# Perceiver block: context cross-attention, causal self-attention, top-two gated low-rank experts

A Trainium2 kernel in Tile, and a series of changes to it. Each change is traced through the code, then its result is given.

For each of 16 batches four generators run: `scores` (layernorm, products with `ctxT`, exponentials), `gather` (weighted sum of `ctx` plus `x`), `project` (queries, keys and values, with a rotation on queries and keys) and `attend` (16 causal heads and the output product, stored to `spill`). At the end `prepare` routes groups of four batches and `experts` applies the gated low-rank weights. Large products run on the tensor engine as three matmuls over a rounded `hi` part and a remainder `lo`, made by `split`. `run` gives every generator step a nominal time, sorts the steps and calls them in that order, which fixes the code order. Tiles share the slots of their tag in `sb`, `const` and `ps`, and Tile inserts the waits between engines and DMAs.

## The inputs

The reference program's inputs, by name, type and shape:

~~~text
x: float32 [16, 128, 512]
ctx_1024: float32 [16, 2048, 512]
L0_attn_Wq_down: float32 [512, 1024]
L0_attn_Wk_down: float32 [512, 1024]
L0_attn_Wv_down: float32 [512, 1024]
L0_attn_Wq_up_c: float32 [64, 16]
L0_attn_Wq_up_e: float32 [64, 16]
L0_attn_Wk_up_c: float32 [64, 16]
L0_attn_Wk_up_e: float32 [64, 16]
L0_attn_Wv_up: float32 [64, 32]
L0_attn_Wc: float32 [512, 512]
L0_ffn_Wr: float32 [8, 512]
L0_ffn_A: float32 [8, 64, 512]
L0_ffn_Bw: float32 [8, 512, 64]
~~~

## The kernel

This version passes the check below.

~~~python
import math
from contextlib import ExitStack
import numpy as np
import concourse.bass as bass
import concourse.tile as tile
from concourse import bacc, mybir
from concourse._compat import with_exitstack
from concourse.bass_utils import run_bass_kernel_spmd
F32 = mybir.dt.float32
F32R = mybir.dt.float32r
AF = mybir.ActivationFunctionType
ALU = mybir.AluOpType
AX = mybir.AxisListType
PSUM = bass.MemoryType.PSUM
DRAM = bass.MemoryType.DRAM
P = 128
B, S, V, D = 16, 128, 2048, 512
H, L, DH = 16, 64, 32
DE = DH // 2
E, R = 8, 64
KC = D // P
VC = V // 512
HC = H // 4
GB = 4
EPS = 1e-5
SCALE = 1.0 / math.sqrt(DH)
NEG = -1e30
C_ID, C_MASK, C_COS, C_SIN, C_RANK = 0, 128, 256, 272, 288
C_N = 296
POOL_T = (3, 7)
POOL_N = (3, 7)
AHEAD = 2
def constants():
    c = np.zeros((P, C_N), np.float32)
    c[:, C_ID : C_ID + P] = np.eye(P)
    c[:, C_MASK : C_MASK + P] = np.where(np.tril(np.ones((S, S), bool)), 0.0, NEG)
    inv = (1.0 / np.float32(10000.0) ** (np.arange(0, DE, 2, dtype=np.float32) / DE)).astype(np.float32)
    freqs = np.arange(S, dtype=np.float32)[:, None] * inv[None, :]
    emb = np.concatenate((freqs, freqs), axis=-1)
    c[:, C_COS : C_COS + DE] = np.cos(emb)
    c[:, C_SIN : C_SIN + DE] = np.sin(emb) * np.tile(np.array([-1.0, 1.0], np.float32), DE // 2)
    c[:, C_RANK : C_RANK + E] = np.arange(E, 0, -1)
    return c
class Split:
    def __init__(self, hi, lo):
        self.hi, self.lo = hi, lo
    def __getitem__(self, at):
        return Split(self.hi[at], self.lo[at])
    def flat(self, pattern):
        return Split(self.hi.rearrange(pattern), self.lo.rearrange(pattern))
@with_exitstack
def perceiver_block(ctx: ExitStack, tc: tile.TileContext, io: dict, out: bass.AP):
    nc = tc.nc
    const = ctx.enter_context(tc.tile_pool(name="const", bufs=1))
    sb = ctx.enter_context(tc.tile_pool(name="sb", bufs=1))
    ps = ctx.enter_context(tc.tile_pool(name="ps", bufs=1, space=PSUM))
    dram = ctx.enter_context(tc.tile_pool(name="dram", bufs=1, space=DRAM))
    BUFS = {
        "stage": 4, "ctx_hi": 5, "ctx_lo": 5, "sc": 2,
        "pT_hi": 2, "pT_lo": 2, "x": 2, "h": 1, "h1": 1, "hT_hi": 1, "hT_lo": 1, "hT1_hi": 1, "hT1_lo": 1, "x1": 3, "f2k": 2, "vv": 2,
        "qk": 1, "qT_hi": 1, "qT_lo": 1, "att": 3, "aT": 2,
    }
    def new(tag, shape, name, dt=F32):
        return sb.tile(shape, dt, tag=tag, name=name, bufs=BUFS.get(tag, 2))
    PBUFS = {
        "sc": 2, "trB": 1, "av": 1, "tr": 2, "acc": 2}
    def bank(tag, name):
        return ps.tile([P, 512], F32, tag=tag, name=name, bufs=PBUFS[tag])
    def new_split(tag, shape, name):
        return Split(
            new(f"{tag}_hi", shape, f"{name}_hi", F32R), new(f"{tag}_lo", shape, f"{name}_lo", F32R)
        )
    def split(dst, src, low=None):
        nc.scalar.copy(dst.hi, src)
        (low or nc.vector).tensor_tensor(dst.lo, src, dst.hi.bitcast(F32), ALU.subtract)
    def product(acc, a, b, start, stop):
        nc.tensor.matmul(acc, a.hi, b.hi, start=start, stop=False)
        nc.tensor.matmul(acc, a.hi, b.lo, start=False, stop=False)
        nc.tensor.matmul(acc, a.lo, b.hi, start=False, stop=stop)
    cst = const.tile([P, C_N], F32, name="cst")
    nc.sync.dma_start(cst, io["consts"])
    ident = cst[:, C_ID : C_ID + P]
    mask = cst[:, C_MASK : C_MASK + S]
    mhalf = const.tile([P, 1], F32, name="mhalf")
    nc.gpsimd.memset(mhalf, -0.5)
    kb = Split(
        const.tile([P, HC, 4, S], F32R, name="kb_hi"), const.tile([P, HC, 4, S], F32R, name="kb_lo")
    )
    nc.gpsimd.memset(kb.hi.bitcast(F32), 0.0)
    nc.gpsimd.memset(kb.lo.bitcast(F32), 0.0)
    spill = dram.tile([B, S, D], F32, name="spill")
    rest_of = dram.tile([B, S, D], F32, name="rest_of")
    w_r = const.tile([P, KC, E], F32, name="w_r")
    nc.gpsimd.dma_start(w_r, io["WrT"].rearrange("(c p) n -> p c n", p=P))
    def small(n, tag, name, parts=P):
        return new(tag, [parts, n], name)
    def layernorm(src, name, tag="h"):
        stats = small(6, "stats", f"st_{name}")
        nc.vector.bn_stats(stats, src)
        mv = small(2, "mv", f"mv_{name}")
        nc.vector.bn_aggr(mv, stats)
        rstd = small(1, "rstd", f"rs_{name}")
        nc.gpsimd.tensor_scalar_add(rstd, mv[:, 1:2], EPS)
        nc.gpsimd.tensor_tensor(rstd, rstd, mhalf, ALU.pow)
        h = new(tag, [P, D], f"h_{name}")
        nc.vector.tensor_scalar(h, src, mv[:, 0:1], rstd, ALU.subtract, ALU.mult)
        return h
    def turned(src, name, at=0, tag="tr"):
        tr = bank(tag, f"tr_{name}")
        for c in range(4):
            nc.tensor.transpose(
                tr[:, c * P : (c + 1) * P], src[:, at + c * P : at + (c + 1) * P], ident
            )
        return tr
    def blocks(tr):
        return tr.rearrange("p (c t) -> p c t", c=4)
    w = {}
    def load_weights():
        for n in "qkvc":
            w[n] = Split(
                const.tile([P, KC, D], F32R, name=f"w_{n}_hi", tag=f"w_{n}_hi", bufs=1),
                const.tile([P, KC, D], F32R, name=f"w_{n}_lo", tag=f"w_{n}_lo", bufs=1),
            ) if n != "c" else None
        ups = {}
        for n in "qkv":
            up = ups[n] = const.tile([P, 2 * DH], F32, name=f"up_{n}")
            nc.gpsimd.memset(up, 0.0)
            for j in range(2):
                rows, at = slice(j * L, (j + 1) * L), j * DH
                if n == "v":
                    nc.gpsimd.dma_start(up[rows, at : at + DH], io["Wv_up"])
                else:
                    nc.gpsimd.dma_start(up[rows, at : at + DE], io[f"W{n}_up_c"])
                    nc.gpsimd.dma_start(up[rows, at + DE : at + DH], io[f"W{n}_up_e"])
        for n in "qkv":
            down = []
            for g, part in enumerate(("hi", "lo")):
                t = const.tile([P, 4, D], F32, tag=f"w_c_{part}", name=f"down_{n}_{g}", bufs=1)
                nc.sync.dma_start(
                    t, io[f"W{n}_downT"][g * 512 : (g + 1) * 512].rearrange("(a p) c -> p a c", p=P)
                )
                down.append(t)
            yield
            for c in range(KC):
                fold = bank("acc", f"fold_{n}_{c}")
                for pair in range(H // 2):
                    nc.tensor.matmul(
                        fold[:, pair * 2 * DH : (pair + 1) * 2 * DH],
                        down[pair // 4][:, pair % 4, c * P : (c + 1) * P],
                        ups[n],
                        start=True,
                        stop=True,
                    )
                split(w[n][:, c, :], fold)
                yield
        w["c"] = Split(
            const.tile([P, KC, D], F32R, name="w_c_hi", tag="w_c_hi", bufs=1),
            const.tile([P, KC, D], F32R, name="w_c_lo", tag="w_c_lo", bufs=1),
        )
        for i in range(2):
            t = new("stage", [P, 2, D], f"wc_{i}")
            nc.sync.dma_start(t, io["Wc"].rearrange("(c p) n -> p c n", p=P)[:, 2 * i : 2 * i + 2])
            split(w["c"][:, 2 * i : 2 * i + 2, :], t)
        yield
    class Stream:
        def __init__(self, tag, source, pool_parts):
            self.tag, self.source, self.pool_parts = tag, source, pool_parts
            self.ready, self.n = {}, 0
        def get(self, k):
            while self.n < min(k + 1 + AHEAD, 2 * VC * B):
                i = self.n
                t = new("stage", [P, 2, 512], f"{self.tag}_st_{i}")
                nc.sync.dma_start(t, self.source(*divmod(i, 2 * VC)))
                s = new_split("ctx", [P, 2, 512], f"{self.tag}_{i}")
                split(s, t, nc.gpsimd if i % (2 * VC) in self.pool_parts else None)
                self.ready[i] = s
                self.n += 1
            return self.ready.pop(k)
    def source_T(b, i):
        v, half = divmod(i, 2)
        return io["ctxT"][b, half * 256 : (half + 1) * 256, v * 512 : (v + 1) * 512].rearrange(
            "(c p) n -> p c n", p=P
        )
    def source_N(b, i):
        return io["ctx"][b, i * 256 : (i + 1) * 256].rearrange("(j p) d -> p j d", p=P)
    stream_T = Stream("ctxT", source_T, POOL_T)
    stream_N = Stream("ctx", source_N, POOL_N)
    state, tokens, heads = {}, {}, {}
    def scores(b):
        x = new("x", [P, D], f"x_{b}")
        nc.sync.dma_start(x, io["x"][b])
        h = layernorm(x, f"1_{b}", "h1")
        yield
        hT = new_split("hT1", [P, KC, S], f"hT1_{b}")
        split(hT, blocks(turned(h, f"1_{b}", 0, "trB")))
        yield
        sc = []
        mx = small(VC, "mx", f"mx_{b}")
        for v in range(VC):
            acc = bank("sc", f"psc_{b}_{v}")
            if v % 2 == 0:
                sc.append(new("sc", [P, 1024], f"sc_{b}_{v}"))
            for half in range(2):
                ct = stream_T.get((b * VC + v) * 2 + half)
                for j in range(2):
                    c = 2 * half + j
                    product(acc, hT[:, c, :], ct[:, j, :], c == 0, c == KC - 1)
                if half == 1:
                    nc.vector.tensor_scalar(
                        sc[-1][:, v % 2 * 512 : (v % 2 + 1) * 512], acc, 1.0, None, ALU.mult, ALU.max,
                        accum_out=mx[:, v : v + 1],
                    )
                yield
        nm = small(1, "nm", f"nm_{b}")
        nc.vector.tensor_reduce(nm, mx, AX.X, ALU.max, negate=True)
        parts = small(2, "parts", f"parts_{b}")
        for i in range(2):
            nc.scalar.activation(sc[i], sc[i], AF.Exp, bias=nm, accum_out=parts[:, i : i + 1])
        den = small(1, "den", f"den_{b}")
        nc.gpsimd.tensor_tensor(den, parts[:, :1], parts[:, 1:], ALU.add)
        rden = small(1, "rden", f"rden_{b}")
        nc.vector.reciprocal(rden, den)
        state[b] = (sc, rden)
        yield
    def gather(b):
        sc, rden = state.pop(b)
        def turn(v):
            pT = new_split("pT", [P, 4, P], f"pT_{b}_{v}")
            split(pT, blocks(turned(sc[v // 2], f"p_{b}_{v}", v % 2 * 512, "trB")))
            return pT
        acc = bank("av", f"av_{b}")
        ahead = turn(0)
        yield
        for v in range(VC):
            now = ahead
            if v == VC - 1:
                x = new("x", [P, D], f"xx_{b}")
                nc.sync.dma_start(x, io["x"][b])
            for half in range(2):
                ct = stream_N.get((b * VC + v) * 2 + half)
                for j in range(2):
                    n = 2 * half + j
                    product(
                        acc, now[:, n, :], ct[:, j, :],
                        v == 0 and n == 0, v == VC - 1 and n == 3,
                    )
                if half == 0 and v + 1 < VC:
                    ahead = turn(v + 1)
                yield
        x1 = new("x1", [P, D], f"x1_{b}")
        nc.vector.scalar_tensor_tensor(x1, acc, rden, x, ALU.mult, ALU.add)
        tokens[b] = x1
        yield
    def project(b):
        x1 = tokens.pop(b)
        h = layernorm(x1, f"2_{b}")
        hT = new_split("hT", [P, KC, S], f"hT2_{b}")
        yield
        split(hT, blocks(turned(h, f"2_{b}")))
        yield
        qk = new("qk", [P, 2, D], f"qk_{b}")
        vv = new("vv", [P, D], f"vv_{b}")
        for i, n in enumerate("qkv"):
            acc = bank("acc", f"{n}_{b}")
            for c in range(KC):
                product(acc, hT[:, c, :], w[n][:, c, :], c == 0, c == KC - 1)
                if c == 1:
                    yield
            nc.scalar.copy(vv if n == "v" else qk[:, i, :], acc)
            if n == "k":
                e = qk.rearrange("p i (h f) -> p (i h) f", f=DH)[:, :, DE:]
                rot = new("f2k", [P, 2 * H, DE], f"rot_{b}")
                for odd in range(2):
                    nc.gpsimd.tensor_tensor(
                        rot[:, :, odd::2],
                        e[:, :, 1 - odd :: 2],
                        cst[:, None, C_SIN + odd : C_SIN + DE : 2].to_broadcast([P, 2 * H, DE // 2]),
                        ALU.mult,
                    )
                nc.vector.tensor_tensor(
                    e, e, cst[:, None, C_COS : C_COS + DE].to_broadcast([P, 2 * H, DE]), ALU.mult
                )
                nc.vector.tensor_tensor(e, e, rot, ALU.add)
            yield
        qT = new_split("qT", [P, HC, S], f"qT_{b}")
        split(qT, blocks(turned(qk[:, 0, :], f"q_{b}")))
        kT = blocks(turned(qk[:, 1, :], f"k_{b}"))
        for j in range(4):
            rows = slice(j * DH, (j + 1) * DH)
            split(kb[rows, :, j, :], kT[rows])
        heads[b] = (x1, qT, vv)
        yield
    def attend(b):
        x1, qT, vv = heads.pop(b)
        nmx = small(H, "nmx", f"nmx_{b}")
        sm = small(H, "sm", f"sm_{b}")
        rsm = small(H, "rsm", f"rsm_{b}")
        atts = []
        for c in range(HC):
            acc = bank("acc", f"pss_{b}_{c}")
            product(acc, qT[:, c, :], kb[:, c].flat("p h t -> p (h t)"), True, True)
            att = new("att", [P, 4, S], f"att_{b}_{c}")
            hs = slice(4 * c, 4 * c + 4)
            for i in range(4):
                nc.vector.tensor_tensor_reduce(
                    att[:, i, :], acc[:, i * S : (i + 1) * S], mask, 1.0, -3e38, ALU.add, ALU.max,
                    accum_out=nmx[:, 4 * c + i : 4 * c + i + 1],
                )
            nc.vector.tensor_scalar_mul(nmx[:, hs], nmx[:, hs], -SCALE)
            for i in range(4):
                at = 4 * c + i
                nc.scalar.activation(
                    att[:, i, :], att[:, i, :], AF.Exp,
                    bias=nmx[:, at : at + 1], scale=SCALE, accum_out=sm[:, at : at + 1],
                )
            nc.vector.reciprocal(rsm[:, hs], sm[:, hs])
            nc.gpsimd.tensor_tensor(
                att, att, rsm[:, hs, None].to_broadcast([P, 4, S]), ALU.mult
            )
            atts.append(att)
            yield
        acc = bank("acc", f"y_{b}")
        for c in range(HC):
            aT = new("aT", [P, 4, S], f"aT_{b}_{c}")
            nc.scalar.copy(
                aT, blocks(turned(atts[c].rearrange("p h t -> p (h t)"), f"a_{b}_{c}"))
            )
            for j in range(4):
                at = c * P + j * DH
                nc.tensor.matmul(
                    acc[j * DH : (j + 1) * DH, c * P : (c + 1) * P],
                    vv[:, at : at + DH], aT[:, j, :], start=True, stop=True,
                )
            yield
        yT = new_split("hT", [P, HC, S], f"yT_{b}")
        split(yT, blocks(acc))
        acc = bank("acc", f"o_{b}")
        yield
        for c in range(HC):
            product(acc, yT[:, c, :], w["c"][:, c, :], c == 0, c == HC - 1)
        x2 = new("f2k", [P, D], f"x2_{b}")
        nc.vector.tensor_tensor(x2, acc, x1, ALU.add)
        nc.gpsimd.dma_start(spill[b], x2)
        yield
    def load_experts():
        for n, key in (("a", "AT"), ("b", "BT")):
            w[n] = []
            for i in range(2):
                t = new("stage", [P, 2, D], f"w{n}_{i}")
                nc.sync.dma_start(t, io[key].rearrange("(c p) n -> p c n", p=P)[:, 2 * i : 2 * i + 2])
                s = new_split("ctx", [P, 2, D], f"w_{n}_{i}")
                split(s, t)
                w[n].append(s)
        yield
    def prepare(b0):
        shape = [P, KC, GB, S]
        n = "kq"[b0 // GB % 2]
        hT = Split(
            const.tile(shape, F32R, tag=f"w_{n}_hi", name=f"hT3_hi_{b0}", bufs=1),
            const.tile(shape, F32R, tag=f"w_{n}_lo", name=f"hT3_lo_{b0}", bufs=1),
        )
        first = small(KC * GB, "first", f"first_{b0}")
        for g in range(GB):
            x2 = new("x", [P, D], f"x3_{b0}_{g}")
            nc.sync.dma_start(x2, spill[b0 + g])
            h = layernorm(x2, f"3_{b0}_{g}", "h1")
            r = new("hT1_hi", [P, D], f"res_{b0}_{g}")
            nc.gpsimd.tensor_tensor(r, x2, h, ALU.add)
            nc.sync.dma_start(rest_of[b0 + g], r)
            split(hT[:, :, g, :], blocks(turned(h, f"3_{b0}_{g}", 0, "trB")))
            yield
        first = first.rearrange("p (c g) -> p c g", c=KC)
        nc.gpsimd.tensor_tensor(
            first, hT.hi[:, :, :, 0].bitcast(F32), hT.lo[:, :, :, 0].bitcast(F32), ALU.add
        )
        lg = bank("av", f"lg_{b0}")
        for c in range(KC):
            nc.tensor.matmul(
                lg[:GB, :E], first[:, c, :], w_r[:, c, :], start=(c == 0), stop=(c == KC - 1)
            )
        def tiny(n, tag):
            return sb.tile([GB, n], F32, tag=f"g_{tag}", name=f"g_{tag}_{b0}", bufs=1)
        rank = cst[:GB, C_RANK : C_RANK + E]
        z = tiny(E, "z")
        nc.vector.tensor_copy(z, lg[:GB, :E])
        top, best = [], []
        for n in range(2):
            m, key, k, one = tiny(1, f"m{n}"), tiny(E, f"key{n}"), tiny(1, f"k{n}"), tiny(E, f"one{n}")
            nc.vector.tensor_reduce(m, z, AX.X, ALU.max)
            nc.vector.scalar_tensor_tensor(key, z, m, rank, ALU.is_equal, ALU.mult)
            nc.vector.tensor_reduce(k, key, AX.X, ALU.max)
            nc.vector.tensor_scalar(one, rank, k, None, ALU.is_equal)
            top.append(m)
            best.append(one)
            if n == 0:
                rest = tiny(E, "rest")
                nc.vector.scalar_tensor_tensor(rest, one, -3e38, z, ALU.mult, ALU.add)
                z = rest
        nm, ex, dn = tiny(1, "nm"), tiny(1, "ex"), tiny(1, "dn")
        nc.vector.tensor_scalar_mul(nm, top[0], -1.0)
        nc.scalar.activation(ex, top[1], AF.Exp, bias=nm)
        nc.vector.tensor_scalar_add(dn, ex, 1.0)
        nc.vector.reciprocal(dn, dn)
        gate = tiny(E, "gate")
        nc.vector.scalar_tensor_tensor(gate, best[1], ex, best[0], ALU.mult, ALU.add)
        wide = new("hT1_lo", [GB, E, R], f"wide_{b0}")
        nc.vector.tensor_scalar(wide, gate[:, :, None].to_broadcast([GB, E, R]), dn, None, ALU.mult)
        yield
        gp = bank("av", f"gp_{b0}")
        for m in range(KC):
            nc.tensor.matmul(
                gp[:, m * GB : (m + 1) * GB],
                wide.rearrange("b e r -> b (e r)")[:, m * P : (m + 1) * P],
                ident[:GB, :GB],
                start=True,
                stop=True,
            )
        gT = small(KC * GB, "gT", f"gT_{b0}")
        nc.vector.tensor_copy(gT, gp[:, : KC * GB])
        group[b0] = (hT, gT)
        yield
    def experts(b0):
        hT, gT = group.pop(b0)
        mid = []
        for m in range(KC):
            if m % 2 == 0:
                pair = Split(
                    new("stage", [P, 2, GB, S], f"mid_hi_{b0}_{m}", F32R),
                    new("stage", [P, 2, GB, S], f"mid_lo_{b0}_{m}", F32R),
                )
            acc = bank("sc", f"mid_{b0}_{m}")
            for c in range(KC):
                product(
                    acc,
                    w["a"][c // 2][:, c % 2, m * P : (m + 1) * P],
                    hT[:, c].flat("p g t -> p (g t)"),
                    c == 0,
                    c == KC - 1,
                )
            gated = new("pT_lo", [P, GB, S], f"gated_{b0}_{m}")
            nc.vector.tensor_tensor(
                gated,
                acc.rearrange("p (g t) -> p g t", g=GB),
                gT[:, m * GB : (m + 1) * GB, None].to_broadcast([P, GB, S]),
                ALU.mult,
            )
            split(pair[:, m % 2], gated)
            mid.append(pair[:, m % 2])
            yield
        for g in range(GB):
            acc = bank("sc", f"ffn_{b0}_{g}")
            for m in range(KC):
                product(acc, mid[m][:, g, :], w["b"][m // 2][:, m % 2, :], m == 0, m == KC - 1)
            res = new("pT_hi", [P, D], f"back_{b0}_{g}")
            nc.sync.dma_start(res, rest_of[b0 + g])
            o = new("vv", [P, D], f"out_{b0}_{g}")
            nc.vector.tensor_tensor(o, acc, res, ALU.add)
            nc.gpsimd.dma_start(out[b0 + g], o)
            yield
    def run(jobs):
        steps = []
        for n, (g, count, start, end) in enumerate(jobs):
            steps += [(start + (k + 0.5) / count * (end - start), n, g) for k in range(count)]
            steps.append((end, n, g))
        for _, _, g in sorted(steps, key=lambda s: s[:2]):
            next(g, None)
        for g, *_ in jobs:
            for _ in g:
                raise AssertionError("a job has more steps than it said")
    group = {}
    folding = load_weights()
    jobs = [(folding, 16, 0.0, 1.6)]
    for b in range(B):
        jobs += [
            (scores(b), 11, b - 0.25, b + 1.0),
            (gather(b), 10, b + 1.1, b + 2.15),
            (project(b), 9, b + 2.25, b + 3.0),
            (attend(b), 10, b + 3.1, b + 4.0),
        ]
    t = B + 1.2
    jobs.append((load_experts(), 1, t, t))
    for n in range(B // GB):
        jobs.append((prepare(n * GB), 7, t, t + 0.4))
        t = max(t + 0.4, B + 1.5)
        jobs.append((experts(n * GB), 9, t, t + 0.5))
        t += 0.1 if n + 2 < B // GB else 1.0
    run(jobs)
def kernel(**inputs):
    def laid(a):
        return np.ascontiguousarray(a)
    p = {k.removeprefix("L0_attn_").removeprefix("L0_ffn_"): np.asarray(v) for k, v in inputs.items()}
    arrays = {
        "x": laid(p["x"]),
        "ctx": laid(p["ctx_1024"]),
        "ctxT": laid(p["ctx_1024"].transpose(0, 2, 1)),
        "Wq_downT": laid(p["Wq_down"].T),
        "Wk_downT": laid(p["Wk_down"].T),
        "Wv_downT": laid(p["Wv_down"].T),
        "Wq_up_c": laid(p["Wq_up_c"]),
        "Wq_up_e": laid(p["Wq_up_e"]),
        "Wk_up_c": laid(p["Wk_up_c"]),
        "Wk_up_e": laid(p["Wk_up_e"]),
        "Wv_up": laid(p["Wv_up"]),
        "Wc": laid(p["Wc"]),
        "WrT": laid(p["Wr"].T),
        "AT": laid(p["A"].reshape(E * R, D).T),
        "BT": laid(p["Bw"].transpose(0, 2, 1).reshape(E * R, D)),
        "consts": constants(),
    }
    nc = bacc.Bacc("TRN2", target_bir_lowering=False, num_devices=1)
    io = {
        n: nc.dram_tensor(f"in_{n}_dram", a.shape, F32, kind="ExternalInput").ap()
        for n, a in arrays.items()
    }
    out = nc.dram_tensor("out_0_dram", (B, S, D), F32, kind="ExternalOutput").ap()
    with tile.TileContext(nc, schedule_with_timeline_sim=True) as tc:
        perceiver_block(tc, io, out)
    r = run_bass_kernel_spmd(nc, [{f"in_{n}_dram": a for n, a in arrays.items()}], core_ids=[0])
    return r.results[0]["out_0_dram"]
~~~

## The check

Each version is built for the chip and then run in the instruction-level simulator with its race detector on. The run must end, and the outputs must be finite and agree with the reference within bounds. A version can fail by a data race (a PSUM bank conflict among them), a semaphore race, a deadlock, NaN or inf, wrong values, a read of memory that it has not written, or a refusal by the build. The simulator fills memory that was never written with NaN and refuses most reads of bytes that still belong to an earlier tile. Tile gives a tile its slot at its first write; tiles of one tag take their slots in the order in which the code first writes them, while other ready work may be reordered; a deadlock over slots is found when the kernel is built.

## Change 1, to the kernel above

~~~diff
--- before.py
+++ after.py
@@ -56,9 +56,9 @@
     ps = ctx.enter_context(tc.tile_pool(name="ps", bufs=1, space=PSUM))
     dram = ctx.enter_context(tc.tile_pool(name="dram", bufs=1, space=DRAM))
     BUFS = {
-        "stage": 4, "ctx_hi": 5, "ctx_lo": 5, "sc": 2,
-        "pT_hi": 2, "pT_lo": 2, "x": 2, "h": 1, "h1": 1, "hT_hi": 1, "hT_lo": 1, "hT1_hi": 1, "hT1_lo": 1, "x1": 3, "f2k": 2, "vv": 2,
-        "qk": 1, "qT_hi": 1, "qT_lo": 1, "att": 3, "aT": 2,
+        "stage": 4, "ctxT_hi": 2, "ctxT_lo": 2, "ctx_hi": 2, "ctx_lo": 2, "sc": 2,
+        "pT_hi": 2, "pT_lo": 2, "x": 3, "h": 1, "h1": 1, "hT_hi": 1, "hT_lo": 1, "hT1_hi": 1, "hT1_lo": 1, "x1": 3, "f2k": 2, "vv": 2,
+        "qk": 1, "qT_hi": 1, "qT_lo": 1, "att": 4, "aT": 2,
     }
     def new(tag, shape, name, dt=F32):
         return sb.tile(shape, dt, tag=tag, name=name, bufs=BUFS.get(tag, 2))
@@ -171,7 +171,7 @@
                 i = self.n
                 t = new("stage", [P, 2, 512], f"{self.tag}_st_{i}")
                 nc.sync.dma_start(t, self.source(*divmod(i, 2 * VC)))
-                s = new_split("ctx", [P, 2, 512], f"{self.tag}_{i}")
+                s = new_split(self.tag, [P, 2, 512], f"{self.tag}_{i}")
                 split(s, t, nc.gpsimd if i % (2 * VC) in self.pool_parts else None)
                 self.ready[i] = s
                 self.n += 1
@@ -194,12 +194,10 @@
         hT = new_split("hT1", [P, KC, S], f"hT1_{b}")
         split(hT, blocks(turned(h, f"1_{b}", 0, "trB")))
         yield
-        sc = []
+        sc = new("sc", [P, V], f"sc_{b}")
         mx = small(VC, "mx", f"mx_{b}")
         for v in range(VC):
             acc = bank("sc", f"psc_{b}_{v}")
-            if v % 2 == 0:
-                sc.append(new("sc", [P, 1024], f"sc_{b}_{v}"))
             for half in range(2):
                 ct = stream_T.get((b * VC + v) * 2 + half)
                 for j in range(2):
@@ -207,35 +205,29 @@
                     product(acc, hT[:, c, :], ct[:, j, :], c == 0, c == KC - 1)
                 if half == 1:
                     nc.vector.tensor_scalar(
-                        sc[-1][:, v % 2 * 512 : (v % 2 + 1) * 512], acc, 1.0, None, ALU.mult, ALU.max,
+                        sc[:, v * 512 : (v + 1) * 512], acc, 1.0, None, ALU.mult, ALU.max,
                         accum_out=mx[:, v : v + 1],
                     )
                 yield
         nm = small(1, "nm", f"nm_{b}")
         nc.vector.tensor_reduce(nm, mx, AX.X, ALU.max, negate=True)
-        parts = small(2, "parts", f"parts_{b}")
-        for i in range(2):
-            nc.scalar.activation(sc[i], sc[i], AF.Exp, bias=nm, accum_out=parts[:, i : i + 1])
         den = small(1, "den", f"den_{b}")
-        nc.gpsimd.tensor_tensor(den, parts[:, :1], parts[:, 1:], ALU.add)
+        nc.scalar.activation(sc, sc, AF.Exp, bias=nm, accum_out=den)
         rden = small(1, "rden", f"rden_{b}")
         nc.vector.reciprocal(rden, den)
-        state[b] = (sc, rden)
+        state[b] = (x, sc, rden)
         yield
     def gather(b):
-        sc, rden = state.pop(b)
+        x, sc, rden = state.pop(b)
         def turn(v):
             pT = new_split("pT", [P, 4, P], f"pT_{b}_{v}")
-            split(pT, blocks(turned(sc[v // 2], f"p_{b}_{v}", v % 2 * 512, "trB")))
+            split(pT, blocks(turned(sc, f"p_{b}_{v}", v * 512, "trB")))
             return pT
         acc = bank("av", f"av_{b}")
         ahead = turn(0)
         yield
         for v in range(VC):
             now = ahead
-            if v == VC - 1:
-                x = new("x", [P, D], f"xx_{b}")
-                nc.sync.dma_start(x, io["x"][b])
             for half in range(2):
                 ct = stream_N.get((b * VC + v) * 2 + half)
                 for j in range(2):
@@ -343,22 +335,24 @@
         nc.gpsimd.dma_start(spill[b], x2)
         yield
     def load_experts():
-        for n, key in (("a", "AT"), ("b", "BT")):
+        for n, tag, key in (("a", "ctxT", "AT"), ("b", "ctx", "BT")):
             w[n] = []
             for i in range(2):
                 t = new("stage", [P, 2, D], f"w{n}_{i}")
                 nc.sync.dma_start(t, io[key].rearrange("(c p) n -> p c n", p=P)[:, 2 * i : 2 * i + 2])
-                s = new_split("ctx", [P, 2, D], f"w_{n}_{i}")
+                s = new_split(tag, [P, 2, D], f"w_{n}_{i}")
                 split(s, t)
                 w[n].append(s)
         yield
     def prepare(b0):
         shape = [P, KC, GB, S]
-        n = "kq"[b0 // GB % 2]
-        hT = Split(
-            const.tile(shape, F32R, tag=f"w_{n}_hi", name=f"hT3_hi_{b0}", bufs=1),
-            const.tile(shape, F32R, tag=f"w_{n}_lo", name=f"hT3_lo_{b0}", bufs=1),
-        )
+        if b0 // GB % 2:
+            hT = Split(
+                const.tile(shape, F32R, tag="w_q_hi", name=f"hT3_hi_{b0}", bufs=1),
+                const.tile(shape, F32R, tag="w_q_lo", name=f"hT3_lo_{b0}", bufs=1),
+            )
+        else:
+            hT = Split(new("sc", shape, f"hT3_hi_{b0}", F32R), new("sc", shape, f"hT3_lo_{b0}", F32R))
         first = small(KC * GB, "first", f"first_{b0}")
         for g in range(GB):
             x2 = new("x", [P, D], f"x3_{b0}_{g}")
~~~

The change gives the two context streams separate two-slot tags, stores scores in one `sc` tile, carries `x` from `scores` into `gather`, resizes other tags, and puts even groups' `hT` in `sc` slots. Two things are to be checked: whether each tile `Stream.get` writes ahead can obtain one of two slots without blocking its own readers, and whether both `sc` slots are released before `prepare` writes `hT`.

`get(k)` fills tiles up to `k + 2` before the products of tile `k`, so with two slots the write of `k + 2` finds `k` and `k + 1` held. The products that read `k` follow in the same step. They need only `hT` or `now`, the bank `acc` and tile `k`, all supplied by earlier code. They are therefore ready while the `split` of `k + 2` waits; they release `k`, and the waiting `split` then frees its `stage` tile. `load_experts` stands at 17.2, after the last product that reads a stream tile, at 16.99, and keeps two `ctxT` and two `ctx` tiles.

`scores(b)` first writes `sc` at b + 0.15, and `gather(b)` reads it last in `turn(3)` at b + 1.68. The tile of batch b + 2 is written at b + 2.15 and finds a free slot. For batch 15 the last read stands at 16.68, and `prepare(0)` writes its `hT` pair at 17.23, so both slots are free. `experts(0)` ends at 18.1, before `prepare(8)` writes the next pair at 18.23.

Verdict: it passes the check.

Result: the version passed the check.

## Change 2, to the kernel above

~~~diff
--- before.py
+++ after.py
@@ -56,6 +56,7 @@
     ps = ctx.enter_context(tc.tile_pool(name="ps", bufs=1, space=PSUM))
     dram = ctx.enter_context(tc.tile_pool(name="dram", bufs=1, space=DRAM))
     BUFS = {
+        "yT_hi": 1, "yT_lo": 1,
         "stage": 4, "ctx_hi": 5, "ctx_lo": 5, "sc": 2,
         "pT_hi": 2, "pT_lo": 2, "x": 2, "h": 1, "h1": 1, "hT_hi": 1, "hT_lo": 1, "hT1_hi": 1, "hT1_lo": 1, "x1": 3, "f2k": 2, "vv": 2,
         "qk": 1, "qT_hi": 1, "qT_lo": 1, "att": 3, "aT": 2,
@@ -63,6 +64,7 @@
     def new(tag, shape, name, dt=F32):
         return sb.tile(shape, dt, tag=tag, name=name, bufs=BUFS.get(tag, 2))
     PBUFS = {
+        "yT_hi": 1, "yT_lo": 1,
         "sc": 2, "trB": 1, "av": 1, "tr": 2, "acc": 2}
     def bank(tag, name):
         return ps.tile([P, 512], F32, tag=tag, name=name, bufs=PBUFS[tag])
@@ -86,12 +88,9 @@
     kb = Split(
         const.tile([P, HC, 4, S], F32R, name="kb_hi"), const.tile([P, HC, 4, S], F32R, name="kb_lo")
     )
-    nc.gpsimd.memset(kb.hi.bitcast(F32), 0.0)
-    nc.gpsimd.memset(kb.lo.bitcast(F32), 0.0)
     spill = dram.tile([B, S, D], F32, name="spill")
     rest_of = dram.tile([B, S, D], F32, name="rest_of")
     w_r = const.tile([P, KC, E], F32, name="w_r")
-    nc.gpsimd.dma_start(w_r, io["WrT"].rearrange("(c p) n -> p c n", p=P))
     def small(n, tag, name, parts=P):
         return new(tag, [parts, n], name)
     def layernorm(src, name, tag="h"):
@@ -332,7 +331,7 @@
                     vv[:, at : at + DH], aT[:, j, :], start=True, stop=True,
                 )
             yield
-        yT = new_split("hT", [P, HC, S], f"yT_{b}")
+        yT = new_split("yT", [P, HC, S], f"yT_{b}")
         split(yT, blocks(acc))
         acc = bank("acc", f"o_{b}")
         yield
@@ -343,6 +342,7 @@
         nc.gpsimd.dma_start(spill[b], x2)
         yield
     def load_experts():
+        nc.sync.dma_start(w_r, io["WrT"].rearrange("(c p) n -> p c n", p=P))
         for n, key in (("a", "AT"), ("b", "BT")):
             w[n] = []
             for i in range(2):
@@ -353,12 +353,18 @@
                 w[n].append(s)
         yield
     def prepare(b0):
-        shape = [P, KC, GB, S]
-        n = "kq"[b0 // GB % 2]
-        hT = Split(
-            const.tile(shape, F32R, tag=f"w_{n}_hi", name=f"hT3_hi_{b0}", bufs=1),
-            const.tile(shape, F32R, tag=f"w_{n}_lo", name=f"hT3_lo_{b0}", bufs=1),
-        )
+        shape = [P, 2, GB, S]
+        hT = []
+        for i in range(2):
+            if b0 // GB % 2:
+                hi, lo = (
+                    const.tile(shape, F32R, tag=f"w_{'qk'[i]}_{n}", name=f"hT3_{n}_{b0}_{i}", bufs=1)
+                    for n in ("hi", "lo")
+                )
+            else:
+                hi = new(("sc", "ctx_hi")[i], shape, f"hT3_hi_{b0}_{i}", F32R)
+                lo = new(("sc", "ctx_lo")[i], shape, f"hT3_lo_{b0}_{i}", F32R)
+            hT.append(Split(hi, lo))
         first = small(KC * GB, "first", f"first_{b0}")
         for g in range(GB):
             x2 = new("x", [P, D], f"x3_{b0}_{g}")
@@ -367,12 +373,18 @@
             r = new("hT1_hi", [P, D], f"res_{b0}_{g}")
             nc.gpsimd.tensor_tensor(r, x2, h, ALU.add)
             nc.sync.dma_start(rest_of[b0 + g], r)
-            split(hT[:, :, g, :], blocks(turned(h, f"3_{b0}_{g}", 0, "trB")))
+            tr = blocks(turned(h, f"3_{b0}_{g}", 0, "trB"))
+            for i in range(2):
+                split(hT[i][:, :, g, :], tr[:, 2 * i : 2 * i + 2])
             yield
         first = first.rearrange("p (c g) -> p c g", c=KC)
-        nc.gpsimd.tensor_tensor(
-            first, hT.hi[:, :, :, 0].bitcast(F32), hT.lo[:, :, :, 0].bitcast(F32), ALU.add
-        )
+        for i in range(2):
+            nc.gpsimd.tensor_tensor(
+                first[:, 2 * i : 2 * i + 2],
+                hT[i].hi[:, :, :, 0].bitcast(F32),
+                hT[i].lo[:, :, :, 0].bitcast(F32),
+                ALU.add,
+            )
         lg = bank("av", f"lg_{b0}")
         for c in range(KC):
             nc.tensor.matmul(
@@ -433,7 +445,7 @@
                 product(
                     acc,
                     w["a"][c // 2][:, c % 2, m * P : (m + 1) * P],
-                    hT[:, c].flat("p g t -> p (g t)"),
+                    hT[c // 2][:, c % 2].flat("p g t -> p (g t)"),
                     c == 0,
                     c == KC - 1,
                 )
@@ -469,21 +481,26 @@
                 raise AssertionError("a job has more steps than it said")
     group = {}
     folding = load_weights()
-    jobs = [(folding, 16, 0.0, 1.6)]
+    jobs = [(folding, 16, -0.1, 0.9)]
+    first = [
+        ((-0.6, 0.5), (0.5, 1.1), (1.1, 1.6), (1.6, 2.2)),
+        ((0.6, 1.5), (1.5, 2.2), (2.25, 2.9), (2.9, 3.6)),
+        ((1.4, 2.4), (2.5, 3.4), (3.5, 4.2), (4.25, 5.0)),
+    ]
     for b in range(B):
-        jobs += [
-            (scores(b), 11, b - 0.25, b + 1.0),
-            (gather(b), 10, b + 1.1, b + 2.15),
-            (project(b), 9, b + 2.25, b + 3.0),
-            (attend(b), 10, b + 3.1, b + 4.0),
-        ]
-    t = B + 1.2
-    jobs.append((load_experts(), 1, t, t))
-    for n in range(B // GB):
-        jobs.append((prepare(n * GB), 7, t, t + 0.4))
-        t = max(t + 0.4, B + 1.5)
-        jobs.append((experts(n * GB), 9, t, t + 0.5))
-        t += 0.1 if n + 2 < B // GB else 1.0
+        o = b - 0.6
+        times = ((o - 0.25, o + 1.0), (o + 1.1, o + 2.15), (o + 2.25, o + 3.0), (o + 3.1, o + 4.0))
+        if b < len(first):
+            times = first[b]
+        for job, count, when in zip((scores, gather, project, attend), (11, 10, 9, 10), times):
+            jobs.append((job(b), count, *when))
+    t = B - 0.6
+    jobs.append((load_experts(), 1, t + 0.9, t + 0.9))
+    for n, (p0, p1, e0, e1) in enumerate(
+        ((1.16, 1.4, 1.4, 1.9), (1.5, 1.9, 1.9, 2.4), (2.0, 2.4, 2.4, 2.9), (3.05, 3.3, 3.3, 3.9))
+    ):
+        jobs.append((prepare(n * GB), 7, t + p0, t + p1))
+        jobs.append((experts(n * GB), 9, t + e0, t + e1))
     run(jobs)
 def kernel(**inputs):
     def laid(a):
~~~

The change removes the `kb` memsets, moves the `w_r` load into `load_experts`, gives `yT` its own tags, splits the expert `hT` into halves, and retimes the jobs. Two things are to be checked: whether every element of `kb` that `attend` multiplies has been written beforehand, and whether the slots `prepare` takes from `sc`, `ctx_hi`, `w_q_hi` and `w_k_hi` are released by their earlier readers.

`kb` is a pair of `[P, HC, 4, S]` tiles, and after the diff its one writer is `split(kb[rows, :, j, :], kT[rows])` in `project`. For each j this fills 32 partitions, and on them only block j of the four. Three quarters of every partition's row is never written. `attend(0)` multiplies `kb[:, c].flat("p h t -> p (h t)")`, which is all 128 partitions and all 512 columns, and `product` takes `b.hi` first. The first `pss` matmul, with c = 0, therefore reads bytes of `kb_hi` that nothing has written. A chip would be harmed too: the matmul sums over all partitions, so blocks that must be zero would add stale data to every head's scores.

The slots hold. `gather(15)` reads `sc` last at 16.08 and its last stream tile at 16.39, and `prepare(0)` writes from 16.58. `prepare(4)` waits for `w_q_hi` and `w_k_hi` until the products of `project(15)` at 16.94 and 17.11, which use `hT`, `acc` and `qk`; `prepare` holds none of these.

Verdict: it reads memory that it has not written, or goes out of bounds.

Result: the version read memory that it had not written, or went out of bounds.

~~~text
RuntimeError: Attempt to read data for sbuf tensor kb_hi_70 (id: 8) accessed memory that's partially uninitialized
~~~

## Change 3, to the kernel above

~~~diff
--- before.py
+++ after.py
@@ -56,14 +56,13 @@
     ps = ctx.enter_context(tc.tile_pool(name="ps", bufs=1, space=PSUM))
     dram = ctx.enter_context(tc.tile_pool(name="dram", bufs=1, space=DRAM))
     BUFS = {
-        "stage": 4, "ctx_hi": 5, "ctx_lo": 5, "sc": 2,
-        "pT_hi": 2, "pT_lo": 2, "x": 2, "h": 1, "h1": 1, "hT_hi": 1, "hT_lo": 1, "hT1_hi": 1, "hT1_lo": 1, "x1": 3, "f2k": 2, "vv": 2,
-        "qk": 1, "qT_hi": 1, "qT_lo": 1, "att": 3, "aT": 2,
+        "stage": 4, "ctxT_hi": 2, "ctxT_lo": 2, "ctx_hi": 2, "ctx_lo": 2, "sc": 2,
+        "pT_hi": 2, "pT_lo": 2, "x": 3, "h": 1, "h1": 1, "hT_hi": 1, "hT_lo": 1, "hT1_hi": 1, "hT1_lo": 1, "x1": 2, "f2k": 3,
+        "qk": 1, "qT_hi": 1, "qT_lo": 1, "att": 4, "aT": 2,
     }
     def new(tag, shape, name, dt=F32):
         return sb.tile(shape, dt, tag=tag, name=name, bufs=BUFS.get(tag, 2))
-    PBUFS = {
-        "sc": 2, "trB": 1, "av": 1, "tr": 2, "acc": 2}
+    PBUFS = {"sc": 2, "trB": 1, "av": 1, "tr": 2, "acc": 2}
     def bank(tag, name):
         return ps.tile([P, 512], F32, tag=tag, name=name, bufs=PBUFS[tag])
     def new_split(tag, shape, name):
~~~

The change edits slot counts only: `ctx_hi` and `ctx_lo` get two, `ctxT` entries are added, `x` and `f2k` get three, `x1` two, `att` four, and the `vv` entry goes. Two things are to be checked: whether two `x1` slots cover every token tile held between `gather` and `attend`, and whether the `ctx` slots suffice for both streams and all tiles `load_experts` keeps.

`gather(b)` writes `x1` at b + 2.10 and `attend(b)` reads it last, for `x2`, at b + 3.96. The tile of batch b + 2 is written at b + 4.10, when only that of b + 1 is live. Two `x1` slots cover it.

`Stream.get` and `load_experts` still call `new_split("ctx", ...)`, so the `ctxT` entries serve no tile and `ctx_hi` falls from five slots to two. A stream's tile is released by the products of its own step. `load_experts` instead keeps four tiles, each read by every `experts`. `w_a_0_hi` and `w_a_1_hi` fill both slots, and `w_b_0_hi` waits for one of them.

They are released only after the `mid` products of `experts(12)`. The `sc` banks of those products come, in code order, behind the `ffn` banks of `experts(0)`, and an `ffn` product reads `w["b"]`, which is the waiting tile. The circle is closed. `wb_0` and `wb_1` also stay unsplit in two of four `stage` slots, so the second `mid` pair of `experts(0)` waits too.

Verdict: it deadlocks.

Result: the version deadlocked.

~~~text
DeadlockException: Deadlock detected!
Tile w_b_0_hi_7838 (needed by I-7840, InstTensorCopy from kernel.py::73) is waiting for a slot of tag 'ctx_hi' of pool 'sb' (bufs=2); all of that tag's slots are held by w_a_0_hi_7826, w_a_1_hi_7832.
Tile back_0_2_8426 (needed by I-8427, InstDMACopy from kernel.py::454) is waiting for a slot of tag 'pT_hi' of pool 'sb' (bufs=2); all of that tag's slots are held by back_0_0_8283, back_0_1_8334.
Tile mid_hi_0_2_8174 (needed by I-8191, InstTensorCopy from kernel.py::73) is waiting for a slot of tag 'stage' of pool 'sb' (bufs=4); all of that tag's slots are held by mid_hi_0_0_8091, mid_lo_0_0_8092, wb_0_7836, wb_1_7842.
[cut]
~~~

## Change 4, to the kernel above

~~~diff
--- before.py
+++ after.py
@@ -56,6 +56,7 @@
     ps = ctx.enter_context(tc.tile_pool(name="ps", bufs=1, space=PSUM))
     dram = ctx.enter_context(tc.tile_pool(name="dram", bufs=1, space=DRAM))
     BUFS = {
+        "yT_hi": 1, "yT_lo": 1,
         "stage": 4, "ctx_hi": 5, "ctx_lo": 5, "sc": 2,
         "pT_hi": 2, "pT_lo": 2, "x": 2, "h": 1, "h1": 1, "hT_hi": 1, "hT_lo": 1, "hT1_hi": 1, "hT1_lo": 1, "x1": 3, "f2k": 2, "vv": 2,
         "qk": 1, "qT_hi": 1, "qT_lo": 1, "att": 3, "aT": 2,
@@ -63,6 +64,7 @@
     def new(tag, shape, name, dt=F32):
         return sb.tile(shape, dt, tag=tag, name=name, bufs=BUFS.get(tag, 2))
     PBUFS = {
+        "yT_hi": 1, "yT_lo": 1,
         "sc": 2, "trB": 1, "av": 1, "tr": 2, "acc": 2}
     def bank(tag, name):
         return ps.tile([P, 512], F32, tag=tag, name=name, bufs=PBUFS[tag])
@@ -116,6 +118,8 @@
         return tr.rearrange("p (c t) -> p c t", c=4)
     w = {}
     def load_weights():
+        nc.gpsimd.memset(kb.hi.bitcast(F32), 0.0)
+        nc.gpsimd.memset(kb.lo.bitcast(F32), 0.0)
         for n in "qkvc":
             w[n] = Split(
                 const.tile([P, KC, D], F32R, name=f"w_{n}_hi", tag=f"w_{n}_hi", bufs=1),
@@ -128,10 +132,10 @@
             for j in range(2):
                 rows, at = slice(j * L, (j + 1) * L), j * DH
                 if n == "v":
-                    nc.gpsimd.dma_start(up[rows, at : at + DH], io["Wv_up"])
+                    nc.sync.dma_start(up[rows, at : at + DH], io["Wv_up"])
                 else:
-                    nc.gpsimd.dma_start(up[rows, at : at + DE], io[f"W{n}_up_c"])
-                    nc.gpsimd.dma_start(up[rows, at + DE : at + DH], io[f"W{n}_up_e"])
+                    nc.sync.dma_start(up[rows, at : at + DE], io[f"W{n}_up_c"])
+                    nc.sync.dma_start(up[rows, at + DE : at + DH], io[f"W{n}_up_e"])
         for n in "qkv":
             down = []
             for g, part in enumerate(("hi", "lo")):
@@ -332,7 +336,7 @@
                     vv[:, at : at + DH], aT[:, j, :], start=True, stop=True,
                 )
             yield
-        yT = new_split("hT", [P, HC, S], f"yT_{b}")
+        yT = new_split("yT", [P, HC, S], f"yT_{b}")
         split(yT, blocks(acc))
         acc = bank("acc", f"o_{b}")
         yield
@@ -343,6 +347,7 @@
         nc.gpsimd.dma_start(spill[b], x2)
         yield
     def load_experts():
+        nc.sync.dma_start(w_r, io["WrT"].rearrange("(c p) n -> p c n", p=P))
         for n, key in (("a", "AT"), ("b", "BT")):
             w[n] = []
             for i in range(2):
@@ -353,12 +358,18 @@
                 w[n].append(s)
         yield
     def prepare(b0):
-        shape = [P, KC, GB, S]
-        n = "kq"[b0 // GB % 2]
-        hT = Split(
-            const.tile(shape, F32R, tag=f"w_{n}_hi", name=f"hT3_hi_{b0}", bufs=1),
-            const.tile(shape, F32R, tag=f"w_{n}_lo", name=f"hT3_lo_{b0}", bufs=1),
-        )
+        shape = [P, 2, GB, S]
+        hT = []
+        for i in range(2):
+            if b0 // GB % 2:
+                hi, lo = (
+                    const.tile(shape, F32R, tag=f"w_{'qk'[i]}_{n}", name=f"hT3_{n}_{b0}_{i}", bufs=1)
+                    for n in ("hi", "lo")
+                )
+            else:
+                hi = new(("sc", "ctx_hi")[i], shape, f"hT3_hi_{b0}_{i}", F32R)
+                lo = new(("sc", "ctx_lo")[i], shape, f"hT3_lo_{b0}_{i}", F32R)
+            hT.append(Split(hi, lo))
         first = small(KC * GB, "first", f"first_{b0}")
         for g in range(GB):
             x2 = new("x", [P, D], f"x3_{b0}_{g}")
@@ -367,12 +378,18 @@
             r = new("hT1_hi", [P, D], f"res_{b0}_{g}")
             nc.gpsimd.tensor_tensor(r, x2, h, ALU.add)
             nc.sync.dma_start(rest_of[b0 + g], r)
-            split(hT[:, :, g, :], blocks(turned(h, f"3_{b0}_{g}", 0, "trB")))
+            tr = blocks(turned(h, f"3_{b0}_{g}", 0, "trB"))
+            for i in range(2):
+                split(hT[i][:, :, g, :], tr[:, 2 * i : 2 * i + 2])
             yield
         first = first.rearrange("p (c g) -> p c g", c=KC)
-        nc.gpsimd.tensor_tensor(
-            first, hT.hi[:, :, :, 0].bitcast(F32), hT.lo[:, :, :, 0].bitcast(F32), ALU.add
-        )
+        for i in range(2):
+            nc.gpsimd.tensor_tensor(
+                first[:, 2 * i : 2 * i + 2],
+                hT[i].hi[:, :, :, 0].bitcast(F32),
+                hT[i].lo[:, :, :, 0].bitcast(F32),
+                ALU.add,
+            )
         lg = bank("av", f"lg_{b0}")
         for c in range(KC):
             nc.tensor.matmul(
@@ -433,7 +450,7 @@
                 product(
                     acc,
                     w["a"][c // 2][:, c % 2, m * P : (m + 1) * P],
-                    hT[:, c].flat("p g t -> p (g t)"),
+                    hT[c // 2][:, c % 2].flat("p g t -> p (g t)"),
                     c == 0,
                     c == KC - 1,
                 )
@@ -469,21 +486,26 @@
                 raise AssertionError("a job has more steps than it said")
     group = {}
     folding = load_weights()
-    jobs = [(folding, 16, 0.0, 1.6)]
+    jobs = [(folding, 16, -0.1, 0.9)]
+    first = [
+        ((-0.6, 0.5), (0.5, 1.1), (1.1, 1.6), (1.6, 2.2)),
+        ((0.6, 1.5), (1.5, 2.2), (2.25, 2.9), (2.9, 3.6)),
+        ((1.4, 2.4), (2.5, 3.4), (3.5, 4.2), (4.25, 5.0)),
+    ]
     for b in range(B):
-        jobs += [
-            (scores(b), 11, b - 0.25, b + 1.0),
-            (gather(b), 10, b + 1.1, b + 2.15),
-            (project(b), 9, b + 2.25, b + 3.0),
-            (attend(b), 10, b + 3.1, b + 4.0),
-        ]
-    t = B + 1.2
-    jobs.append((load_experts(), 1, t, t))
-    for n in range(B // GB):
-        jobs.append((prepare(n * GB), 7, t, t + 0.4))
-        t = max(t + 0.4, B + 1.5)
-        jobs.append((experts(n * GB), 9, t, t + 0.5))
-        t += 0.1 if n + 2 < B // GB else 1.0
+        o = b - 0.6
+        times = ((o - 0.25, o + 1.0), (o + 1.1, o + 2.15), (o + 2.25, o + 3.0), (o + 3.1, o + 4.0))
+        if b < len(first):
+            times = first[b]
+        for job, count, when in zip((scores, gather, project, attend), (11, 10, 9, 10), times):
+            jobs.append((job(b), count, *when))
+    t = B - 0.6
+    jobs.append((load_experts(), 1, t + 0.9, t + 0.9))
+    for n, (p0, p1, e0, e1) in enumerate(
+        ((1.16, 1.4, 1.4, 1.9), (1.5, 1.9, 1.9, 2.4), (2.0, 2.4, 2.4, 2.9), (3.05, 3.3, 3.3, 3.9))
+    ):
+        jobs.append((prepare(n * GB), 7, t + p0, t + p1))
+        jobs.append((experts(n * GB), 9, t + e0, t + e1))
     run(jobs)
 def kernel(**inputs):
     def laid(a):
~~~

The change adds `yT` tags, repeats the `kb` memsets in `load_weights` and the `w_r` load in `load_experts`, moves up-weight DMAs to sync, halves the expert `hT`, and retimes jobs. Two things are to be checked: whether the second `kb` memsets precede every `split` into `kb`, and whether `prepare` can obtain its `ctx_hi`, `w_q_hi` and `w_k_hi` slots without blocking the tiles' remaining readers.

`load_weights` is a generator, and its first step stands at -0.07 in `run`. There the second memsets cover all of `kb.hi` and `kb.lo`. The first `split` into `kb` is in the last step of `project(0)`, at 1.57, and Tile orders the two writes of one tile. The memsets run once, so no later `kT` is erased.

At 16.3 `load_experts` writes four `ctx` tiles beside the one stream tile still unread: five of five slots. `gather(15)` reads that tile at 16.39, so `prepare(0)` finds a slot for `hT[1]` at 16.58. Its two `sc` slots were read last at 16.08.

`prepare(4)` writes `w_q_hi` and `w_k_hi` at 16.93, ahead of reads by `project(15)` at 16.94 for q and up to 17.11 for k. Its `split` calls wait, holding the `trB` bank and at most slots of `x`, `h1`, `hT1_hi` and the layernorm statistics; the layernorm of `project(15)` stands earlier, at 16.69. The remaining products and copies need `hT`, `acc` and `qk`, so they run and release both weights.

Verdict: it passes the check.

Result: the version passed the check.

## Change 5, on top of change 4

~~~diff
--- before.py
+++ after.py
@@ -88,12 +88,9 @@
     kb = Split(
         const.tile([P, HC, 4, S], F32R, name="kb_hi"), const.tile([P, HC, 4, S], F32R, name="kb_lo")
     )
-    nc.gpsimd.memset(kb.hi.bitcast(F32), 0.0)
-    nc.gpsimd.memset(kb.lo.bitcast(F32), 0.0)
     spill = dram.tile([B, S, D], F32, name="spill")
     rest_of = dram.tile([B, S, D], F32, name="rest_of")
     w_r = const.tile([P, KC, E], F32, name="w_r")
-    nc.gpsimd.dma_start(w_r, io["WrT"].rearrange("(c p) n -> p c n", p=P))
     def small(n, tag, name, parts=P):
         return new(tag, [parts, n], name)
     def layernorm(src, name, tag="h"):
~~~

The change deletes the two `kb` memsets and the `w_r` load at the kernel's head, leaving those in `load_weights` and `load_experts`. Two things are to be checked: whether the memsets in `load_weights` come before the first `split` into `kb` and cover all that `attend` reads, and whether the `w_r` load in `load_experts` comes before the first `lg` matmul in `prepare`.

The body of `load_weights` starts at its first `next`, which `run` places at -0.07. Its two memsets cover the whole of `kb.hi` and `kb.lo`. The first `split(kb[rows, :, j, :], kT[rows])` stands in the last step of `project(0)` at 1.57, and `attend(0)` reads from 1.63 on. Tile orders memset, `split` and matmul because they touch one tile. Each `project` rewrites only the diagonal blocks, so the off-diagonal zeros serve all 16 batches, and every element that `attend` reads has been written.

`w_r` has one reader, the `lg` matmul, which first stands in the fifth step of `prepare(0)` at 16.71. `load_experts` runs at 16.3, and its DMA from the sync queue writes all of `[P, KC, E]`. The matmul comes later in the code and reads that tile, so Tile makes it wait for the DMA's semaphore. By the Trainium skill's DMA page the full count means that all data has landed, so `lg` reads loaded weights.

Verdict: it passes the check.

Result: the version passed the check.

## Change 6, on top of change 1

~~~diff
--- before.py
+++ after.py
@@ -57,7 +57,7 @@
     dram = ctx.enter_context(tc.tile_pool(name="dram", bufs=1, space=DRAM))
     BUFS = {
         "stage": 4, "ctxT_hi": 2, "ctxT_lo": 2, "ctx_hi": 2, "ctx_lo": 2, "sc": 2,
-        "pT_hi": 2, "pT_lo": 2, "x": 3, "h": 1, "h1": 1, "hT_hi": 1, "hT_lo": 1, "hT1_hi": 1, "hT1_lo": 1, "x1": 3, "f2k": 2, "vv": 2,
+        "pT_hi": 2, "pT_lo": 2, "x": 3, "h": 1, "h1": 1, "hT_hi": 1, "hT_lo": 1, "hT1_hi": 1, "hT1_lo": 1, "x1": 2, "f2k": 3,
         "qk": 1, "qT_hi": 1, "qT_lo": 1, "att": 4, "aT": 2,
     }
     def new(tag, shape, name, dt=F32):
~~~

The change lowers `x1` from three slots to two, raises `f2k` from two to three, and drops the `vv` entry so that `new` uses its default. Two things are to be checked: whether `gather` can write a new `x1` without waiting on an `attend` that depends on it, and whether the slot count `vv` now receives covers the tiles live across `project`, `attend` and `experts`.

`gather(b)` writes `x1` in its last step, at b + 2.10 on the clock of `run`. `project(b)` reads it for the layernorm, and `attend(b)` reads it last, for `x2`, at b + 3.96. The tile of batch b + 2 is written at b + 4.10. At that point only the tile of b + 1, written at b + 3.10, is live, so one of two slots is free and the write waits only on instructions earlier in the code. An `attend` never waits for a later `x1`.

`new` uses `BUFS.get(tag, 2)`, so `vv` still receives two slots. `project(b)` writes `vv` at b + 2.88 and `attend(b)` reads it up to b + 3.78, before the next tile at b + 3.88. In the tail the tile of batch 15 holds one slot from 17.88 to 18.78. Each `o` of `experts` written meanwhile takes the other and is released by its own store. One 2 KiB slot leaves `x1` and one joins `f2k`, so the bytes of `sb` are unchanged.

Verdict: it passes the check.

Result: the version passed the check.

## Change 7, on top of change 5

~~~diff
--- before.py
+++ after.py
@@ -499,7 +499,7 @@
     t = B - 0.6
     jobs.append((load_experts(), 1, t + 0.9, t + 0.9))
     for n, (p0, p1, e0, e1) in enumerate(
-        ((1.16, 1.4, 1.4, 1.9), (1.5, 1.9, 1.9, 2.4), (2.0, 2.4, 2.4, 2.9), (3.05, 3.3, 3.3, 3.9))
+        ((0.95, 1.2, 1.2, 1.7), (1.3, 1.7, 1.7, 2.3), (1.8, 2.3, 2.3, 2.9), (3.05, 3.3, 3.3, 3.9))
     ):
         jobs.append((prepare(n * GB), 7, t + p0, t + p1))
         jobs.append((experts(n * GB), 9, t + e0, t + e1))
~~~

The change moves the first three groups' `prepare` and `experts` jobs to new time windows, with `prepare` starting earlier. Two things are to be checked: whether the first `prepare` can take its `sc`, `ctx_hi` and `av` slots while the last `gather` finishes, and whether the second `prepare` can wait for `w_q_hi` and `w_k_hi` without holding anything the last `project` needs.

`gather(15)` reads `sc` last at 16.08, so `prepare(0)`, whose first step stands at 16.37, finds both `sc` slots free. In `ctx_hi` four expert tiles and the last stream tile fill five slots, so the write of `hT[1]` waits for the products at 16.39. Those need `now`, made by `turn(3)`, the bank `av` that `gather` holds, and the stream tile. `prepare(0)` holds `trB`, and `gather` has no `turn` left. `x1` empties `av` at 16.50, before `lg` writes it at 16.51.

`prepare(4)` first writes `w_q_hi` and `w_k_hi` at 16.73, while `project(15)` reads them until 16.94 and 17.11. Waiting, it holds `trB` and slots of `x`, `h1` and the layernorm statistics. `project(15)` has its layernorm at 16.69, earlier in the code, so it takes those statistics slots first. Its remaining steps use `hT`, `tr`, `acc`, `qk`, `f2k`, `vv`, `qT` and `kb`, none of them held by `prepare(4)`. The q and k products therefore run, and both weight slots are released.

Verdict: it passes the check.

Result: the version passed the check.
